# A change to a kernel

A Trainium2 kernel in raw Bass for eight cores. Each change is traced through the code before it is run; then its result is given, and at the end why.

## The inputs

From the reference program:

~~~python
kernel_name = 'mk_macaron_d1_jaxref_1024_4acb8f'
def setup_inputs(seed: int = 0):
    np.random.seed(seed)
    _w = jnp.asarray
    def _L0_attn_setup():
        import jax, jax.numpy as jnp
        import numpy as np
        N_HEADS = 16
        key = jax.random.key(seed)
        k1, k2 = jax.random.split(key)
        B, N, D = (2, 2048, 1024)
        hidden_states = jax.random.normal(k1, (B, N, D), dtype=jnp.float32)
        std = 0.02 / np.sqrt(2.0 * 24 * D)
        queries_weight = jax.random.normal(k2, (D, D), dtype=jnp.float32) * std
        return {'hidden_states': hidden_states, 'queries_weight': queries_weight}
    _L0_attn_in = _L0_attn_setup()
    def _L0_ffn_setup():
        import jax, jax.numpy as jnp
        import numpy as np
        B, N, D = (4, 2048, 1024)
        SPARSITY = 0.01
        key = jax.random.key(seed)
        k1, k2, k3 = jax.random.split(key, 3)
        x = jax.random.normal(k1, (B, N, D), dtype=jnp.float32)
        spatial = jax.random.normal(k2, (D, D), dtype=jnp.float32) * 0.02
        freq = jnp.fft.fft(spatial, axis=-1)
        k = int(D * SPARSITY)
        mag = jnp.abs(freq)
        kth = jax.lax.top_k(mag, k)[0][:, -1:]
        w_sparse = jnp.where(mag >= kth, freq, 0.0 + 0j)
        bias = jax.random.normal(k3, (D,), dtype=jnp.float32) * 0.01
        return {'x': x, 'w_freq_real': jnp.real(w_sparse).astype(jnp.float32), 'w_freq_imag': jnp.imag(w_sparse).astype(jnp.float32), 'bias': bias}
    _L0_ffn_in = _L0_ffn_setup()
    _d = {
        "L0_attn_hidden_states": _L0_attn_in["hidden_states"],
        "L0_attn_queries_weight": _L0_attn_in["queries_weight"],
        "L0_ffn_w_freq_real": _L0_ffn_in["w_freq_real"],
        "L0_ffn_w_freq_imag": _L0_ffn_in["w_freq_imag"],
        "L0_ffn_bias": _L0_ffn_in["bias"],
    }
    _x0 = _d["L0_attn_hidden_states"]
    _d["L0_attn_hidden_states"] = jax.random.normal(jax.random.fold_in(jax.random.key(seed), 1), (8, 4096, 1024), dtype=_x0.dtype)
    del _x0
    return _d
~~~

## The kernel

This version passes the check below. Parts that the changes do not touch are left out, as marked.

~~~python
import contextlib
import numpy as np
import concourse.bass as bass
import concourse.mybir as mybir
from concourse.bass_utils import run_bass_kernel_spmd
F32 = mybir.dt.float32
F16 = mybir.dt.float16
F32R = mybir.dt.float32r
BF16 = mybir.dt.bfloat16
AF = mybir.ActivationFunctionType
ALU = mybir.AluOpType
AX = mybir.AxisListType
D = 1024
T = 4096
NG = T // 128
NP = NG // 2
NH = 16
EPS = 1e-5
# ... lines 19 to 24 stand in the diff
for _P in range(NP):
    if _P:
        RING.append((3, 2 * _P - 1))
    if _P < NP - 1:
        RING += [(1, 2 * _P + 2), (1, 2 * _P + 3)]
    RING.append((3, 2 * _P))
RING.append((3, NG - 1))
RPOS = {item: i for i, item in enumerate(RING)}
def build_program():
    nc = bass.Bass("TRN2", target_bir_lowering=False)
    d_x = nc.dram_tensor("x", [T, D], F32, kind="ExternalInput")
    d_wq = nc.dram_tensor("wq", [D, D], F32, kind="ExternalInput")
    d_wra = nc.dram_tensor("wra", [512, D], F32, kind="ExternalInput")
    d_wrb = nc.dram_tensor("wrb", [512, D], F32, kind="ExternalInput")
    d_wia = nc.dram_tensor("wia", [512, D], F32, kind="ExternalInput")
    d_wib = nc.dram_tensor("wib", [512, D], F32, kind="ExternalInput")
    d_bias = nc.dram_tensor("bias", [D], F32, kind="ExternalInput")
    d_tab = nc.dram_tensor("tab", [D, 512], F32, kind="ExternalInput")
    d_mask = nc.dram_tensor("mask128", [128, 128], F32, kind="ExternalInput")
    d_id = nc.dram_tensor("ident", [128, 128], F32, kind="ExternalInput")
    d_out = nc.dram_tensor("out", [T, D], F32, kind="ExternalOutput")
    with contextlib.ExitStack() as S0:
        E0 = S0.enter_context
        with contextlib.ExitStack() as S2:
            ps_all = S2.enter_context(nc.psum_tensor("ps_all", [128, 4096], F32))
        ps_T = E0(nc.psum_tensor("ps_T", [128, 1024], F32))
        ps_A = [E0(nc.psum_tensor("ps_A0", [128, 1024], F32)),
                E0(nc.psum_tensor("ps_A1", [128, 1024], F32))]
        ps_S = E0(nc.psum_tensor("ps_S", [128, 512], F32))
        def sem(name):
            return E0(nc.semaphore(name))
# ... lines 56 to 74 left out
        m_mf = sem("m_mf")
# ... lines 76 to 87 left out
        m_sz = sem("m_sz")
        m_dx = [sem("m_dx%d" % i) for i in range(NSLOT)]
        m_do = [sem("m_do%d" % i) for i in range(NSLOT)]
        m_bn = {k: sem("m_bn%d" % k) for k in (1, 2, 3)}
        m_mv = {k: sem("m_mv%d" % k) for k in (1, 2, 3)}
        m_ve = {k: sem("m_ve%d" % k) for k in (1, 2, 3)}
        m_rs = {k: sem("m_rs%d" % k) for k in (1, 2, 3)}
        m_n = {k: sem("m_n%d" % k) for k in (1, 2, 3)}
        m_b = {k: sem("m_b%d" % k) for k in (1, 3)}
# ... lines 97 to 112 stand in the diff
        gq = E0(nc.sbuf_tensor("gq", [128, 16], F32))
        sexp = E0(nc.sbuf_tensor("sexp", [128, 2], F32))
        snv = E0(nc.sbuf_tensor("snv", [128, 2], F32))
# ... lines 116 to 122 stand in the diff
        with contextlib.ExitStack() as S1:
            E1 = S1.enter_context
            tst = E1(nc.sbuf_tensor("tst", [128, 4096], F32))
# ... lines 126 to 128 left out
            tV = E1(nc.sbuf_tensor("tV", [128, 4096], F32R))
            gX = E1(nc.sbuf_tensor("gX", [128, 8192], F32R))
            gY = E1(nc.sbuf_tensor("gY", [128, 8192], F32R))
            uX = [E1(nc.sbuf_tensor("uX0", [128, 4096], F32R))]
            uY = [E1(nc.sbuf_tensor("uY0", [128, 4096], F32R))]
# ... lines 134 to 138 left out
            uY.append(E1(nc.sbuf_tensor("uY1", [128, 4096], F32R)))
            vc = E1(nc.sbuf_tensor("vc", [128, 1024], F32))
            vt = E1(nc.sbuf_tensor("vt", [128, 2048], F32))
        nA = [E0(nc.sbuf_tensor("nA%d" % j, [128, 1024], F32)) for j in range(2)]
        R = [E0(nc.sbuf_tensor("R%d" % j, [128, 1024], F32)) for j in range(2)]
        with contextlib.ExitStack() as S1:
            wqA = S1.enter_context(nc.sbuf_tensor("wqA", [128, 4096], F32))
        R += [E0(nc.sbuf_tensor("R%d" % j, [128, 1024], F32)) for j in range(2, NSLOT)]
        with contextlib.ExitStack() as S1:
# ... lines 148 to 164 stand in the diff
        wQY = E0(nc.sbuf_tensor("wQY", [128, 8192], F16))
        pU = [E0(nc.sbuf_tensor("pU%d" % j, [128, 1024], F16)) for j in range(2)]
        E0(nc.sbuf_tensor("pad3", [128, 1024], F32))
        pV = [E0(nc.sbuf_tensor("pV%d" % j, [128, 1024], F16)) for j in range(2)]
        sbias = E0(nc.sbuf_tensor("sbias", [128, 1024], F32))
        pU.append(E0(nc.sbuf_tensor("pU2", [128, 1024], F16)))
        pV.append(E0(nc.sbuf_tensor("pV2", [128, 1024], F16)))
        block = E0(nc.Block())
        def tile128(buf, ob, j):
            return buf[:, 1024 * ob + 128 * j:1024 * ob + 128 * (j + 1)]
# ... lines 175 to 178 left out
        def sc_(m, i):
            return scal[:, 6 * m + i:6 * m + i + 1]
        def sy_load(sy, g):
            sy.dma_start(R[g % NSLOT][:, :], d_x[128 * g:128 * (g + 1), :]
                         ).then_inc(m_dx[g % NSLOT], 16)
        @block.sync
        def _(sy):
# ... lines 186 to 221 left out
            for g in range(NG):
                sy.wait_ge(m_e[3], g + 1)
                sy.dma_start(d_out[128 * g:128 * (g + 1), :], R[g % NSLOT][:, :]
                             ).then_inc(m_do[g % NSLOT], 16)
                if g + NSLOT < NG:
                    sy.wait_ge(m_do[g % NSLOT], 16 * (g // NSLOT + 1))
                    sy_load(sy, g + NSLOT)
            for s in range(NSLOT):
                sy.wait_ge(m_do[s], 16 * len(range(s, NG, NSLOT)))
            sy.wait_ge(m_dsm, 32)
            sy.wait_ge(m_dbias, 16)
        def gp_scales(gp, m, undo):
            gp.wait_ge(m_nv, m + 1)
            gp.tensor_scalar(sc_(m, 5), snv[:, m:m + 1], TINY, None,
                             op0=ALU.add).then_inc(m_sc[m], 1)
            gp.wait_ge(m_sc[m], 1)
            gp.tensor_tensor(sc_(m, 0), sc_(m, 5), sexp[:, 0:1], op=ALU.pow).then_inc(m_sc[m], 1)
            gp.tensor_tensor(sc_(m, 1), sc_(m, 5), sexp[:, 1:2], op=ALU.pow).then_inc(m_sc[m], 1)
            gp.wait_ge(m_sc[m], 3)
            gp.tensor_scalar(sc_(m, 2), sc_(m, 0), WS * (SPH - 1.0), None,
                             op0=ALU.mult).then_inc(m_sc[m], 1)
            gp.tensor_scalar(sc_(m, 3), sc_(m, 0), WS * SPH, None,
                             op0=ALU.mult).then_inc(m_sc[m], 1)
            gp.tensor_scalar(sc_(m, 4), sc_(m, 1), undo / WS, None,
                             op0=ALU.mult).then_inc(m_sc[m], 1)
        def gp_rstd(gp, k, g):
            gp.wait_ge(m_mv[k], g + 1)
# ... lines 249 to 256 stand in the diff
            r = R[g % NSLOT]
            gp.wait_ge(m_n[k], g + 1)
            gp.tensor_tensor(r[:, :], r[:, :], sbias[:, :], op=ALU.add).then_inc(m_b[k], 1)
        @block.gpsimd
        def _(gp):
            gp.memset(s_ones[:, :], 1.0).then_inc(m_ones, 1)
            gp.memset(sexp[:, 0:1], -0.5).then_inc(m_exp, 1)
            gp.memset(sexp[:, 1:2], 0.5).then_inc(m_exp, 1)
            gp.wait_ge(m_exp, 2)
# ... lines 266 to 272 stand in the diff
            gp.wait_ge(m_bh, 1)
            gp_bias(gp, 1, 0)
# ... lines 275 to 281 stand in the diff
                    gp_bias(gp, 3, 2 * P - 1)
                if P < NP:
                    gp_rstd(gp, 2, 2 * P)
                    gp_rstd(gp, 2, 2 * P + 1)
                if P < NP - 1:
# ... lines 287 to 290 left out
                if P < NP:
                    gp_rstd(gp, 3, 2 * P)
                    gp_bias(gp, 3, 2 * P)
        def pe_transpose(pe, k, g, src):
            pe.wait_ge(m_n[k], g + 1)
            for i in range(8):
                last = pe.matmul(ps_T[:, 128 * i:128 * (i + 1)], src[:, 128 * i:128 * (i + 1)],
                                 sid[:, :], is_transpose=True,
                                 start=(i % 4 == 0), stop=(i % 4 == 3))
            last.then_inc(m_t[k], 1)
# ... lines 301 to 308 stand in the diff
            for kb in range(8):
                for h in range(2):
                    pe.matmul(ps_A[a][:, 512 * h:512 * (h + 1)], u[:, 128 * kb:128 * (kb + 1)],
                              wMX[:, 1024 * kb + 512 * h:1024 * kb + 512 * (h + 1)],
                              start=(kb == 0), stop=False)
            pe.wait_ge(m_pv[k], g + 1)
            for kb in range(8):
                for h in range(2):
                    last = pe.matmul(ps_A[a][:, 512 * h:512 * (h + 1)],
                                     v[:, 128 * kb:128 * (kb + 1)],
# ... lines 319 to 385 stand in the diff
                pe.wait_ge(m_tu, y + 1)
                pe.wait_ge(m_tv, y + 1)
                pe.wait_ge(m_gx, 4 * y + 4)
                pe.wait_ge(m_gy, 4 * y + 4)
                for b in range(8):
# ... lines 391 to 393 left out
                    for r in range(4 * y, 4 * y + 4):
                        pe.matmul(bank(b), tile128(gX, r, b), tU[:, 512 * r:512 * (r + 1)],
                                  start=(r == 4 * y), stop=False)
                        last = pe.matmul(bank(b), tile128(gY, r, b),
                                         tV[:, 512 * r:512 * (r + 1)],
                                         start=False, stop=(r == 4 * y + 3))
                    last.then_inc(m_u, 1)
# ... lines 401 to 406 left out
            for at in range(4):
# ... lines 408 to 411 left out
                for n, (x, y) in enumerate(((0, 0), (1, 0), (0, 1), (1, 1))):
                    b = bank(4 * (at % 2) + n)
                    for r in range(4 * y, 4 * y + 4):
# ... lines 415 to 417 left out
                        last = pe.matmul(b, uY[x][:, a0:a0 + 128], tV[:, 512 * r:512 * (r + 1)],
                                         start=False, stop=(r == 4 * y + 3))
                last.then_inc(m_v, 1)
# ... lines 421 to 423 left out
            pe.matmul(ps_A[0][:, 0:8], s_ones[:, :], gq[:, 8:16], start=True,
                      stop=True).then_inc(m_nm, 1)
            pe_transpose(pe, 1, 0, nA[0])
            pe_t_read(pe, 1, 0)
            pe_transpose(pe, 1, 1, nA[1])
            pe.wait_ge(m_nv, 2)
            pe.wait_ge(m_vt, 8)
            pe.wait_ge(m_mx, 8)
            pe.wait_ge(m_my, 8)
            for P in range(NP + 1):
# ... lines 434 to 440 stand in the diff
                    pe_transpose(pe, 3, a + 1, nA[1])
                if P < NP:
                    if P:
                        pe.wait_ge(m_e[2], a1)
                    pe_ffn(pe, 1, a1 + 1, 1)
                    if P:
                        pe_t_read(pe, 3, a + 1)
                    else:
                        pe_t_read(pe, 1, 1)
                    pe_transpose(pe, 2, a1, n2[0])
                if P:
# ... lines 452 to 458 stand in the diff
                    pe_transpose(pe, 2, a1 + 1, n2[1])
                if P:
                    if P < NP:
                        pe.wait_ge(m_e[1], a1 + 2)
# ... lines 463 to 516 stand in the diff
                kk, gg = RING[i - 3]
                se.wait_ge(m_f[kk], gg + 1)
            se.activation(pU[i % 3][:, :], ps_T[:, :], AF.Copy,
                          scale=1.0 / SPH).then_inc(m_pu[k], 1)
        def sc_query(se, P, b):
# ... lines 522 to 538 stand in the diff
            se.wait_ge(m_act, 1)
            for y in range(2):
                se.wait_ge(m_dtab, 32)
                se.activation(tU[:, 2048 * y:2048 * (y + 1)], tst[:, 2048 * y:2048 * (y + 1)],
                              AF.Copy, scale=1.0 / SPL).then_inc(m_tu, 1)
            for t in range(4):
                y, m = t // 2, t % 2
                for n, sem_g in enumerate((m_gc, m_gs)):
                    r = 4 * y + 2 * n + m
                    se.wait_ge(sem_g, 3 * (t + 1))
                    se.activation(gX[:, 1024 * r:1024 * (r + 1)],
                                  gf[:, 1024 * n:1024 * (n + 1)], AF.Copy,
                                  scale=SPL - 1.0).then_inc(m_gx, 1)
# ... lines 552 to 554 left out
                    se.activation(vc[:, :], gf[:, 1024 * n:1024 * (n + 1)], AF.Square,
                                  accum_out=gq[:, i:i + 1]).then_inc(m_gq, 1)
            for i in range(16):
# ... lines 558 to 561 left out
                se.activation(uX[x][:, 512 * b:512 * (b + 1)], bank(b), AF.Copy,
                              scale=SPL - 1.0).then_inc(m_ux, 1)
            se.wait_ge(m_dq[0], 64)
            for j in range(4):
                se.activation(wqA[:, 1024 * j:1024 * (j + 1)], wqA[:, 1024 * j:1024 * (j + 1)],
                              AF.Square, accum_out=gq[:, 8 + j:9 + j]).then_inc(m_qq, 1)
            for at in range(4):
# ... lines 569 to 575 left out
                if at == 1:
                    se.wait_ge(m_dq[1], 64)
                    for j in range(4, 8):
                        if j > 4:
                            se.wait_ge(m_qq, j)
                        se.activation(wMX[:, 7168:8192].bitcast(BF16),
                                      wqA[:, 1024 * (j - 4):1024 * (j - 3)], AF.Square,
                                      accum_out=gq[:, 8 + j:9 + j]).then_inc(m_qq, 1)
                se.wait_ge(m_sc[0], 6)
                for n in range(2):
# ... lines 586 to 589 left out
                    se.activation(wMX[:, 1024 * ab:1024 * (ab + 1)],
                                  mst[at % 2][:, 1024 * n:1024 * (n + 1)],
                                  AF.Copy, scale=sc_(0, 2)).then_inc(m_mx, 1)
            sc_round(se, 1, 0)
            sc_round(se, 1, 1)
            se.wait_ge(m_sc[1], 6)
            for j in (4, 5, 6, 7, 0, 1, 2, 3):
                if j == 0:
                    se.wait_ge(m_dq[2], 64)
                se.activation(wQX[:, 1024 * j:1024 * (j + 1)], wqsrc(j),
                              AF.Copy, scale=sc_(1, 2)).then_inc(m_qx, 1)
# ... lines 601 to 608 stand in the diff
                    sc_round(se, 1, a2)
                if P < NP:
                    sc_query(se, P, 0)
                    sc_query(se, P, 1)
                if P < NP - 1:
# ... lines 614 to 644 stand in the diff
                q0 = 128 * (g % 2)
                t3 = ps_T[:, :].rearrange("p (f q) -> p f q", q=128)
                u3 = qU[:, :].rearrange("p (f q) -> p f q", q=256)
                v3 = qV[:, :].rearrange("p (f q) -> p f q", q=256)
# ... lines 649 to 654 stand in the diff
                                    ps_T[:, :], op0=ALU.mult,
                                    op1=ALU.add).then_inc(m_pv[k], 1)
        def ve_ffn(ve, k, g, a):
# ... lines 658 to 678 stand in the diff
                ve.wait_ge(m_tu, y + 1)
                ve.scalar_tensor_tensor(tV[:, 2048 * y:2048 * (y + 1)],
                                        tU[:, 2048 * y:2048 * (y + 1)].bitcast(F32), 1.0 - SPL,
                                        tst[:, 2048 * y:2048 * (y + 1)], op0=ALU.mult,
                                        op1=ALU.add).then_inc(m_tv, 1)
            for t in range(4):
# ... lines 685 to 692 left out
                ve.tensor_tensor(f_re, re_a, re_b, op=ALU.add).then_inc(m_fold, 1)
                ve.tensor_tensor(f_im, im_a, im_b, op=ALU.add).then_inc(m_fold, 1)
                ve.wait_ge(m_fold, nf + 2)
                ve.tensor_tensor(re_a, re_a, re_b, op=ALU.subtract).then_inc(m_fold, 1)
                ve.tensor_tensor(im_a, im_a, im_b, op=ALU.subtract).then_inc(m_fold, 1)
# ... lines 698 to 710 left out
                for n, (sem_g, p_c, p_s) in enumerate(((m_gc, f_re, f_im), (m_gs, im_a, re_a))):
# ... lines 712 to 714 left out
                    ve.tensor_tensor(g4[:, :, 0, :], c3[:, 0, :, :], c3[:, 1, :, :],
                                     op=ALU.add).then_inc(sem_g, 1)
                    if n == 0:
                        ve.tensor_tensor(g4[:, :, 1, :], s3[:, 1, :, :], s3[:, 0, :, :],
                                         op=ALU.subtract).then_inc(sem_g, 1)
                    else:
                        ve.tensor_tensor(g4[:, :, 1, :], s3[:, 0, :, :], s3[:, 1, :, :],
                                         op=ALU.subtract).then_inc(sem_g, 1)
                    ve.wait_ge(sem_g, 3 * t + 2)
                    ve.tensor_tensor(gf[:, 1024 * n + 256:1024 * n + 257], p_c[:, 0:1],
                                     p_c[:, 512:513], op=ALU.subtract).then_inc(sem_g, 1)
                    ve.wait_ge(sem_g, 3 * t + 3)
                for n in range(2):
                    r = 4 * (t // 2) + 2 * n + t % 2
                    ve.wait_ge(m_gx, 2 * t + n + 1)
                    ve.scalar_tensor_tensor(gY[:, 1024 * r:1024 * (r + 1)],
                                            gf[:, 1024 * n:1024 * (n + 1)], SPL,
                                            gX[:, 1024 * r:1024 * (r + 1)].bitcast(F32),
                                            op0=ALU.mult, op1=ALU.subtract).then_inc(m_gy, 1)
            for i in range(16):
                x, b = i // 8, i % 8
                ve.wait_ge(m_ux, i + 1)
                ve.scalar_tensor_tensor(uY[x][:, 512 * b:512 * (b + 1)], bank(b), SPL,
                                        uX[x][:, 512 * b:512 * (b + 1)].bitcast(F32),
                                        op0=ALU.mult, op1=ALU.subtract).then_inc(m_uy, 1)
            ve.wait_ge(m_nm, 1)
# ... lines 741 to 747 stand in the diff
                b0 = 2048 * (at % 2)
                v3 = ps_all[:, b0:b0 + 1024].rearrange("p (x c) -> p x c", x=2)
# ... lines 750 to 755 left out
                ve.tensor_tensor(t4[:, :, 0, :], v3, c3, op=ALU.add).then_inc(m_vt, 1)
                ve.tensor_tensor(t4[:, :, 1, :], v3, c3, op=ALU.subtract).then_inc(m_vt, 1)
# ... lines 758 to 761 left out
                ve.tensor_tensor(m2[:, 0:1024], vt[:, 0:1024], vt[:, 1024:2048],
                                 op=ALU.add).then_inc(m_mf, 1)
                ve.tensor_tensor(m2[:, 1024:2048], vt[:, 0:1024], vt[:, 1024:2048],
                                 op=ALU.subtract).then_inc(m_mf, 1)
                for n in range(2):
# ... lines 767 to 770 left out
                    ve.scalar_tensor_tensor(wMY[:, 1024 * ab:1024 * (ab + 1)],
                                            m2[:, 1024 * n:1024 * (n + 1)], sc_(0, 3),
                                            wMX[:, 1024 * ab:1024 * (ab + 1)],
                                            op0=ALU.mult, op1=ALU.subtract).then_inc(m_my, 1)
            ve.wait_ge(m_nm, 2)
            ve.tensor_reduce(snv[:, 1:2], ps_A[0][:, 0:8], axis=AX.X,
                             op=ALU.add).then_inc(m_nv, 1)
            ve_rest(ve, 1, 0)
            ve_rest(ve, 1, 1)
            for i, j in enumerate((4, 5, 6, 7, 0, 1, 2, 3)):
# ... lines 781 to 786 left out
                ve.scalar_tensor_tensor(wQY[:, 1024 * j:1024 * (j + 1)], wqsrc(j), sc_(1, 3),
                                        wQX[:, 1024 * j:1024 * (j + 1)],
                                        op0=ALU.mult, op1=ALU.subtract).then_inc(m_qy, 1)
            ve.wait_ge(m_dsm, 32)
            for P in range(NP + 1):
# ... lines 792 to 820 stand in the diff
                        ve.wait_ge(m_t[1], 1)
                    ve_norm(ve, 1, a2, nA[0])
# ... lines 823 to 826 left out
                    ve_norm(ve, 1, b2, nA[1])
                if P:
                    ve_ffn(ve, 3, a, 0)
                if P < NP:
                    ve_rest(ve, 2, b1)
                if P:
# ... lines 833 to 851 stand in the diff
    if "mask" not in _DFT_CACHE:
        even, odd, a = np.arange(0, 512, 2), np.arange(1, 512, 2), np.arange(512)
        rows = []
        for ks in (even, odd):
            ang = (2.0 * np.pi / D) * np.mod(np.outer(ks, a), D)
            rows += [np.cos(ang), np.sin(ang)]
        sign = 1.0 - 2.0 * (a % 2)
        rows[0][0], rows[1][0] = (1.0 + sign) / 2, (1.0 - sign) / 2
        _DFT_CACHE["tab"] = (np.concatenate(rows, 0) / 32.0).astype(np.float32)
# ... lines 861 to 864 left out
def kernel(L0_attn_hidden_states, L0_attn_queries_weight,
# ... lines 866 to 870 left out
    bias = np.ascontiguousarray(np.asarray(L0_ffn_bias, dtype=np.float32))
# ... lines 872 to 892 left out
~~~

## The check

Each version is built for the chip and then run in the instruction-level simulator with its race detector on. The run must end, and the outputs must be finite and agree with the reference within bounds. A version can fail by a data race, a semaphore race, a deadlock, NaN or inf, wrong values, a read of memory that it has not written, or a refusal by the build. The simulator fills memory that was never written with NaN and refuses most reads of bytes that still belong to an earlier tile.

## Change 1, to the kernel above

~~~diff
--- before.py
+++ after.py
@@ -19,6 +19,7 @@
 SPL = 128.0
 SPH = 80.0
 WS = 256.0
+QK = 1.0 / 512.0
 TINY = 1e-36
 NSLOT = 6
 RING = [(1, 0), (1, 1)]
@@ -97,16 +98,23 @@
         m_t = {k: sem("m_t%d" % k) for k in (1, 2, 3)}
         m_pu = {k: sem("m_pu%d" % k) for k in (1, 2, 3)}
         m_pv = {k: sem("m_pv%d" % k) for k in (1, 2, 3)}
-        m_k = sem("m_k")
+        m_vu = sem("m_vu")
+        m_vv = sem("m_vv")
         m_f = {k: sem("m_f%d" % k) for k in (1, 3)}
         m_e = {k: sem("m_e%d" % k) for k in (1, 2, 3)}
         m_q = sem("m_q")
-        m_qe = sem("m_qe")
+        m_px = sem("m_px")
+        m_py = sem("m_py")
         m_s = sem("m_s")
         m_ma = sem("m_ma")
+        m_ax = sem("m_ax")
+        m_ay = sem("m_ay")
         m_st = sem("m_st")
-        m_stc = sem("m_stc")
+        m_su = sem("m_su")
+        m_sv = sem("m_sv")
+        m_in = sem("m_in")
         m_o = sem("m_o")
+        m_mu = {k: sem("m_mu%d" % k) for k in (2, 3)}
         s_ones = E0(nc.sbuf_tensor("s_ones", [128, 128], F32))
         smask = E0(nc.sbuf_tensor("smask", [128, 128], F32))
         sid = E0(nc.sbuf_tensor("sid", [128, 128], F32))
@@ -116,7 +124,7 @@
         scal = E0(nc.sbuf_tensor("scal", [128, 12], F32))
         bnst = {k: [E0(nc.sbuf_tensor("bnst%d%d" % (k, j), [128, 12], F32)) for j in range(2)]
                 for k in (1, 2, 3)}
-        mv = {k: [E0(nc.sbuf_tensor("mv%d%d" % (k, j), [128, 2], F32)) for j in range(2)]
+        mv = {k: [E0(nc.sbuf_tensor("mv%d%d" % (k, j), [128, 4], F32)) for j in range(2)]
               for k in (1, 2, 3)}
         rstd = {k: [E0(nc.sbuf_tensor("rstd%d%d" % (k, j), [128, 2], F32)) for j in range(2)]
                 for k in (1, 2, 3)}
@@ -148,17 +156,22 @@
             wqB = S1.enter_context(nc.sbuf_tensor("wqB", [128, 4096], F32))
         qU = E0(nc.sbuf_tensor("qU", [128, 2048], F16))
         qV = E0(nc.sbuf_tensor("qV", [128, 2048], F16))
-        E0(nc.sbuf_tensor("pad0", [128, 1024], F32))
-        sK = E0(nc.sbuf_tensor("sK", [128, 2048], F32))
-        sQ = E0(nc.sbuf_tensor("sQ", [128, 2048], F32))
-        sS = E0(nc.sbuf_tensor("sS", [128, 1024], F32))
+        sqj = E0(nc.sbuf_tensor("sqj", [128, 1024], F32))
+        qX = E0(nc.sbuf_tensor("qX", [128, 2048], F16))
+        qY = E0(nc.sbuf_tensor("qY", [128, 2048], F16))
+        sX = [E0(nc.sbuf_tensor("sX%d" % j, [128, 2048], F16)) for j in range(2)]
+        sY = [E0(nc.sbuf_tensor("sY%d" % j, [128, 2048], F16)) for j in range(2)]
         wMX = E0(nc.sbuf_tensor("wMX", [128, 8192], F16))
-        E0(nc.sbuf_tensor("pad1", [128, 4096], F32))
+        vU = [E0(nc.sbuf_tensor("vU%d" % j, [128, 1024], F16)) for j in range(2)]
+        vV = [E0(nc.sbuf_tensor("vV%d" % j, [128, 1024], F16)) for j in range(2)]
+        sU = E0(nc.sbuf_tensor("sU", [128, 1024], F16))
+        sV = E0(nc.sbuf_tensor("sV", [128, 1024], F16))
+        E0(nc.sbuf_tensor("pad1", [128, 1024], F32))
         wMY = E0(nc.sbuf_tensor("wMY", [128, 8192], F16))
         with contextlib.ExitStack() as S1:
             mst = [S1.enter_context(nc.sbuf_tensor("mst%d" % j, [128, 2048], F32))
                    for j in range(2)]
-        sc = E0(nc.sbuf_tensor("sc", [128, 2048], F32))
+        sM = [E0(nc.sbuf_tensor("sM%d" % j, [128, 1024], F32)) for j in range(2)]
         n2 = [E0(nc.sbuf_tensor("n2%d" % j, [128, 1024], F32)) for j in range(2)]
         wQX = E0(nc.sbuf_tensor("wQX", [128, 8192], F16))
         E0(nc.sbuf_tensor("pad2", [128, 4096], F32))
@@ -249,8 +262,12 @@
             if g >= 2:
                 gp.wait_ge(m_n[k], g - 1)
             r2 = rstd[k][g % 2]
-            gp.tensor_scalar(r2[:, 0:1], mv[k][g % 2][:, 1:2], EPS, None,
-                             op0=ALU.add).then_inc(m_ve[k], 1)
+            if k == 1:
+                gp.tensor_scalar(r2[:, 0:1], mv[k][g % 2][:, 1:2], EPS, None,
+                                 op0=ALU.add).then_inc(m_ve[k], 1)
+            else:
+                gp.tensor_scalar(r2[:, 0:1], mv[k][g % 2][:, 2:3], 1.0 / D, EPS,
+                                 op0=ALU.mult, op1=ALU.add).then_inc(m_ve[k], 1)
             gp.wait_ge(m_ve[k], g + 1)
             gp.tensor_tensor(r2[:, 1:2], r2[:, 0:1], sexp[:, 0:1], op=ALU.pow).then_inc(m_rs[k], 1)
         def gp_bias(gp, k, g):
@@ -266,7 +283,7 @@
             gp_rstd(gp, 1, 0)
             gp_rstd(gp, 1, 1)
             gp_scales(gp, 0, 0.5)
-            gp_scales(gp, 1, 1.0)
+            gp_scales(gp, 1, 1.0 / QK)
             gp.wait_ge(m_dbias, 16)
             gp.tensor_scalar(sbias[:, :], sbias[:, :], 0.5, None,
                              op0=ALU.mult).then_inc(m_bh, 1)
@@ -275,7 +292,8 @@
             gp_bias(gp, 1, 1)
             gp.wait_ge(m_qx, 8)
             gp.wait_ge(m_qy, 8)
-            gp.memset(sS[:, :], 0.0).then_inc(m_sz, 1)
+            gp.memset(sU[:, :], 0.0).then_inc(m_sz, 1)
+            gp.memset(sV[:, :], 0.0).then_inc(m_sz, 1)
             for P in range(NP + 1):
                 if P:
                     gp_rstd(gp, 3, 2 * P - 1)
@@ -301,8 +319,6 @@
         def pe_t_read(pe, k, g):
             pe.wait_ge(m_pu[k], g + 1)
             pe.wait_ge(m_pv[k], g + 1)
-            if k == 2:
-                pe.wait_ge(m_k, g + 1)
         def pe_ffn(pe, k, g, a):
             u, v = pU[RPOS[k, g] % 3], pV[RPOS[k, g] % 3]
             pe.wait_ge(m_pu[k], g + 1)
@@ -319,67 +335,73 @@
                                      wMY[:, 1024 * kb + 512 * h:1024 * kb + 512 * (h + 1)],
                                      start=False, stop=(kb == 7))
             last.then_inc(m_f[k], 1)
-        def pe_query(pe, P, half):
-            for b in range(4):
-                ob = 4 * half + b
-                slot = ps_A[half][:, 256 * b:256 * (b + 1)]
+        def pe_query(pe, P, blocks):
+            for ob in blocks:
+                slot = ps_A[ob // 4][:, 256 * (ob % 4):256 * (ob % 4 + 1)]
                 for kb in range(8):
                     pe.matmul(slot, tile128(wQX, kb, ob), qU[:, 256 * kb:256 * (kb + 1)],
                               start=(kb == 0), stop=False)
-                if half == 0 and b == 0:
-                    pe.wait_ge(m_pv[2], 2 * P + 2)
                 for kb in range(8):
                     last = pe.matmul(slot, tile128(wQY, kb, ob), qV[:, 256 * kb:256 * (kb + 1)],
                                      start=False, stop=(kb == 7))
-                if b % 2:
+                if ob % 2:
                     last.then_inc(m_q, 1)
-        def pe_attention(pe, g):
+        def pe_score(pe, g, w):
             P, j = g // 2, g % 2
-            for w in range(2):
-                dst = (ps_T, ps_A[0])[w]
-                if w and j:
-                    pe.wait_ge(m_ma, 2 * g)
-                for p in range(4 * w, 4 * w + 4):
-                    pe.wait_ge(m_qe, 4 * P + p // 2 + 1)
+            dst = (ps_T, ps_A[0])[w]
+            pe.wait_ge(m_px, 4 * P + 2 * w + 2)
+            pe.wait_ge(m_py, 4 * P + 2 * w + 2)
+            for p in range(4 * w, 4 * w + 4):
+                t0 = 256 * p + 128 * j
+                for n, (kk, qq) in enumerate(((qU, qX), (qV, qY))):
                     for half in range(2):
-                        t0 = 256 * p + 128 * j
                         c0 = 512 * half + 128 * (p % 4)
-                        last = pe.matmul(dst[:, c0:c0 + 128],
-                                         sK[64 * half:64 * half + 64, t0:t0 + 128],
-                                         sQ[64 * half:64 * half + 64, t0:t0 + 128],
-                                         start=(p % 4 == 0), stop=(p % 4 == 3),
-                                         tile_position=(64 * half, 0))
-                last.then_inc(m_s, 1)
-            if j:
-                pe.wait_ge(m_e[2], g)
+                        rows = slice(64 * half, 64 * half + 64)
+                        last = pe.matmul(dst[:, c0:c0 + 128], kk[rows, t0:t0 + 128],
+                                         qq[rows, t0:t0 + 128],
+                                         start=(p % 4 == 0 and n == 0), stop=(p % 4 == 3 and n == 1),
+                                         tile_position=(64 * half, 0), skip_group_check=True)
+            last.then_inc(m_s, 1)
+        def pe_inter(pe, g):
+            j = g % 2
+            pe.wait_ge(m_su, 2 * g)
+            pe.wait_ge(m_sv, 2 * g)
+            for p in range(8):
+                t0 = 256 * p + 128 * j
+                for n, (qq, ss) in enumerate(((qX, sU), (qY, sV))):
+                    last = pe.matmul(ps_A[1][:, 128 * p:128 * (p + 1)], qq[:, t0:t0 + 128],
+                                     ss[:, 128 * p:128 * (p + 1)],
+                                     start=(p % 4 == 0 and n == 0), stop=False,
+                                     skip_group_check=True)
+            last.then_inc(m_in, 1)
+        def pe_state(pe, g):
+            v = n2[g % 2]
             if g:
-                pe.wait_ge(m_stc, 2 * g)
-                for p in range(8):
-                    pe.matmul(ps_A[1][:, 128 * p:128 * (p + 1)],
-                              sQ[:, 256 * p + 128 * j:256 * p + 128 * j + 128],
-                              sS[:, 128 * p:128 * (p + 1)],
-                              start=(p % 4 == 0), stop=False, skip_group_check=True)
-            v = n2[g % 2]
-            if g < NG - 1:
-                for h in range(NH):
-                    p, half = h // 2, h % 2
-                    last = pe.matmul(ps_S[64 * half:64 * half + 64, 64 * p:64 * p + 64],
-                                     v[:, 64 * h:64 * h + 64], v[:, 64 * h:64 * h + 64],
-                                     start=(g == 0 and h < 2), stop=True,
-                                     skip_group_check=not (g == 0 and h == 0),
-                                     tile_position=(0, 64 * half))
-                last.then_inc(m_st, 1)
-            for w in range(2):
-                pe.wait_ge(m_ma, 2 * g + w + 1)
-                for p in range(4 * w, 4 * w + 4):
-                    for half in range(2):
-                        h = 2 * p + half
-                        c0 = 1024 * w + 512 * half + 128 * (p % 4)
-                        last = pe.matmul(ps_A[1][:, 64 * h:64 * h + 64], sc[:, c0:c0 + 128],
-                                         v[:, 64 * h:64 * h + 64],
-                                         start=(g == 0 and h % 8 == 0), stop=(h % 8 == 7),
-                                         skip_group_check=True)
-            last.then_inc(m_o, 1)
+                pe.wait_ge(m_su, 2 * g)
+                pe.wait_ge(m_sv, 2 * g)
+            for h in range(NH):
+                p, half = h // 2, h % 2
+                last = pe.matmul(ps_S[64 * half:64 * half + 64, 64 * p:64 * p + 64],
+                                 v[:, 64 * h:64 * h + 64], v[:, 64 * h:64 * h + 64],
+                                 start=(g == 0 and h < 2), stop=True,
+                                 skip_group_check=not (g == 0 and h == 0),
+                                 tile_position=(0, 64 * half))
+            last.then_inc(m_st, 1)
+        def pe_value(pe, g, w):
+            j = g % 2
+            pe.wait_ge(m_vv, g + 1)
+            pe.wait_ge(m_ay, 4 * (g // 2) + 2 * w + j + 1)
+            for p in range(4 * w, 4 * w + 4):
+                for half in range(2):
+                    h = 2 * p + half
+                    c0 = 1024 * w + 512 * half + 128 * (p % 4)
+                    for n, (aa, vv) in enumerate(((sX, vU), (sY, vV))):
+                        last = pe.matmul(ps_A[1][:, 64 * h:64 * h + 64], aa[j][:, c0:c0 + 128],
+                                         vv[j][:, 64 * h:64 * h + 64],
+                                         start=(g == 0 and h % 8 == 0 and n == 0),
+                                         stop=(h % 8 == 7 and n == 1), skip_group_check=True)
+            if w:
+                last.then_inc(m_o, 1)
         @block.tensor
         def _(pe):
             for y in range(2):
@@ -434,7 +456,7 @@
                 a, a1, a2 = 2 * P - 2, 2 * P, 2 * P + 2
                 if P < NP:
                     if P:
-                        pe.wait_ge(m_ma, 2 * a1)
+                        pe.wait_ge(m_ma, 4 * P)
                     pe_ffn(pe, 1, a1, 0)
                 if P:
                     pe_t_read(pe, 3, a)
@@ -452,7 +474,7 @@
                     if P < NP:
                         pe.wait_ge(m_e[1], a1 + 1)
                     else:
-                        pe.wait_ge(m_ma, 2 * a1)
+                        pe.wait_ge(m_ma, 4 * P)
                     pe_ffn(pe, 3, a, 0)
                 if P < NP:
                     pe_t_read(pe, 2, a1)
@@ -463,54 +485,64 @@
                     else:
                         pe.wait_ge(m_e[2], a1)
                     pe_ffn(pe, 3, a + 1, 1)
-                if P < NP - 1:
+                if P < NP:
                     pe_t_read(pe, 2, a1 + 1)
-                    pe_transpose(pe, 1, a2, nA[0])
-                if P < NP:
+                    if P < NP - 1:
+                        pe_transpose(pe, 1, a2, nA[0])
                     if P == 0:
                         pe.wait_ge(m_qx, 8)
                         pe.wait_ge(m_qy, 8)
-                    pe.wait_ge(m_pu[2], a1 + 2)
                     if P:
                         pe.wait_ge(m_e[3], a + 1)
                     else:
                         pe.wait_ge(m_e[1], 1)
-                    pe_query(pe, P, 0)
-                if P < NP - 1:
-                    pe_t_read(pe, 1, a2)
-                    pe_transpose(pe, 1, a2 + 1, nA[1])
-                if P < NP:
+                    pe_query(pe, P, range(0, 4))
+                    if P < NP - 1:
+                        pe_t_read(pe, 1, a2)
+                        pe_transpose(pe, 1, a2 + 1, nA[1])
                     if P:
                         pe.wait_ge(m_e[3], a + 2)
                     else:
                         pe.wait_ge(m_e[1], 2)
-                    pe_query(pe, P, 1)
+                    pe_query(pe, P, range(4, 6))
                     if P < NP - 1:
                         pe_t_read(pe, 1, a2 + 1)
-                    else:
-                        pe_t_read(pe, 2, a1 + 1)
-                    pe_attention(pe, a1)
-                    pe.wait_ge(m_ma, 2 * a1 + 2)
-                    pe_attention(pe, a1 + 1)
-                    pe.wait_ge(m_ma, 2 * a1 + 3)
+                    pe_score(pe, a1, 0)
+                    pe_query(pe, P, range(6, 8))
+                    pe.wait_ge(m_ma, 4 * P + 1)
+                    pe_score(pe, a1 + 1, 0)
+                    pe_state(pe, a1)
+                    pe_score(pe, a1, 1)
+                    if P:
+                        pe_inter(pe, a1)
+                    pe_value(pe, a1, 0)
+                    pe_value(pe, a1, 1)
+                    pe.wait_ge(m_ma, 4 * P + 3)
+                    pe_score(pe, a1 + 1, 1)
+                    if P < NP - 1:
+                        pe_state(pe, a1 + 1)
+                    pe.wait_ge(m_e[2], a1 + 1)
+                    pe_inter(pe, a1 + 1)
+                    pe_value(pe, a1 + 1, 0)
+                    pe_value(pe, a1 + 1, 1)
                     pe_transpose(pe, 3, a1, nA[0])
         def sc_round(se, k, g):
             se.wait_ge(m_t[k], g + 1)
             if k == 2:
                 t3 = ps_T[:, :].rearrange("p (f q) -> p f q", q=128)
                 u3 = qU[:, :].rearrange("p (f q) -> p f q", q=256)
-                k3 = sK[:, :].rearrange("p (f q) -> p f q", q=256)
                 q0 = 128 * (g % 2)
                 if g >= 2:
                     se.wait_ge(m_q, 4 * (g // 2))
+                    se.wait_ge(m_s, 4 * (g // 2))
                 else:
                     se.wait_ge(m_qy, 8)
                 se.activation(u3[:, :, q0:q0 + 128], t3, AF.Copy,
                               scale=1.0 / SPH).then_inc(m_pu[2], 1)
                 if g >= 2:
-                    se.wait_ge(m_s, 4 * (g // 2))
-                se.wait_ge(m_pv[2], g + 1)
-                se.activation(k3[:, :, q0:q0 + 128], t3, AF.Copy).then_inc(m_k, 1)
+                    se.wait_ge(m_o, g - 1)
+                se.activation(vU[g % 2][:, :], n2[g % 2][:, :], AF.Copy,
+                              scale=1.0 / SPH).then_inc(m_vu, 1)
                 return
             i = RPOS[k, g]
             if i >= 3:
@@ -522,17 +554,35 @@
             se.wait_ge(m_q, 4 * P + b + 1)
             if P:
                 se.wait_ge(m_o, 2 * P)
-            se.activation(sQ[:, 512 * b:512 * (b + 1)],
+            se.activation(qX[:, 512 * b:512 * (b + 1)],
                           ps_A[b // 2][:, 512 * (b % 2):512 * (b % 2 + 1)], AF.Copy,
-                          scale=sc_(1, 4)).then_inc(m_qe, 1)
+                          scale=QK * (SPH - 1.0)).then_inc(m_px, 1)
+        def sc_score(se, g, w):
+            n = 4 * (g // 2) + 2 * w + g % 2
+            se.wait_ge(m_ma, n + 1)
+            if g >= 2:
+                se.wait_ge(m_o, g - 1)
+            se.activation(sX[g % 2][:, 1024 * w:1024 * (w + 1)], sM[n % 2][:, :], AF.Copy,
+                          scale=SPH - 1.0).then_inc(m_ax, 1)
         def sc_state(se, g):
             se.wait_ge(m_st, g + 1)
-            s4 = sS[:, :].rearrange("p (f h c) -> p f h c", h=2, c=64)
+            if g:
+                se.wait_ge(m_in, g)
+            s4 = sU[:, :].rearrange("p (f h c) -> p f h c", h=2, c=64)
             for half in range(2):
                 rows = slice(64 * half, 64 * half + 64)
                 se.activation(s4[rows, :, half, :],
                               ps_S[rows, :].rearrange("p (f c) -> p f c", c=64),
-                              AF.Copy).then_inc(m_stc, 1)
+                              AF.Copy, scale=1.0 / SPH).then_inc(m_su, 1)
+        def sc_var(se, k, g):
+            m = mv[k][g % 2]
+            se.wait_ge(m_e[k - 1], g + 1)
+            if g >= 2:
+                se.wait_ge(m_n[k], g - 1)
+            se.activation(m[:, 1:2], m[:, 0:1], AF.Copy, scale=-1.0 / D).then_inc(m_mu[k], 1)
+            se.wait_ge(m_mu[k], g + 1)
+            se.activation(sqj[:, :], R[g % NSLOT][:, :], AF.Square, bias=m[:, 1:2],
+                          accum_out=m[:, 2:3]).then_inc(m_mv[k], 1)
         @block.scalar
         def _(se):
             se.preload_act_table(AF.Square).then_inc(m_act, 1)
@@ -601,8 +651,12 @@
             for P in range(NP + 1):
                 a1, a2 = 2 * P, 2 * P + 2
                 if P:
+                    sc_var(se, 3, a1 - 1)
+                    sc_round(se, 3, a1 - 2)
                     sc_round(se, 3, a1 - 1)
                 if P < NP:
+                    sc_var(se, 2, a1)
+                    sc_var(se, 2, a1 + 1)
                     sc_round(se, 2, a1)
                     sc_round(se, 2, a1 + 1)
                 if P < NP - 1:
@@ -614,31 +668,38 @@
                     sc_round(se, 1, a2 + 1)
                 if P < NP:
                     sc_query(se, P, 2)
+                    sc_score(se, a1, 0)
                     sc_query(se, P, 3)
                     if P == 0:
-                        se.wait_ge(m_sz, 1)
+                        se.wait_ge(m_sz, 2)
+                    sc_score(se, a1 + 1, 0)
+                    sc_score(se, a1, 1)
                     sc_state(se, a1)
+                    sc_var(se, 3, a1)
+                    sc_score(se, a1 + 1, 1)
                     if P < NP - 1:
                         sc_state(se, a1 + 1)
-                    sc_round(se, 3, a1)
-        def ve_stats(ve, k, g):
-            r, st = R[g % NSLOT], bnst[k][g % 2]
-            if k == 1:
-                ve.wait_ge(m_dx[g % NSLOT], 16 * (g // NSLOT + 1))
-            else:
-                ve.wait_ge(m_e[k - 1], g + 1)
+        def ve_stats(ve, g):
+            r, st = R[g % NSLOT], bnst[1][g % 2]
+            ve.wait_ge(m_dx[g % NSLOT], 16 * (g // NSLOT + 1))
             for h in range(2):
                 ve.bn_stats(st[:, 6 * h:6 * h + 6], r[:, 512 * h:512 * (h + 1)]
-                            ).then_inc(m_bn[k], 1)
-            ve.wait_ge(m_bn[k], 2 * g + 2)
-            ve.bn_aggr(mv[k][g % 2][:, :], st[:, :].rearrange("p (c s) -> p c s", s=6)
-                       ).then_inc(m_mv[k], 1)
+                            ).then_inc(m_bn[1], 1)
+            ve.wait_ge(m_bn[1], 2 * g + 2)
+            ve.bn_aggr(mv[1][g % 2][:, 0:2], st[:, :].rearrange("p (c s) -> p c s", s=6)
+                       ).then_inc(m_mv[1], 1)
         def ve_norm(ve, k, g, dst):
             ve.wait_ge(m_mv[k], g + 1)
             ve.wait_ge(m_rs[k], g + 1)
-            ve.tensor_scalar(dst[:, :], R[g % NSLOT][:, :], mv[k][g % 2][:, 0:1],
-                             rstd[k][g % 2][:, 1:2], op0=ALU.subtract,
-                             op1=ALU.mult).then_inc(m_n[k], 1)
+            m = mv[k][g % 2]
+            if k == 1:
+                ve.tensor_scalar(dst[:, :], R[g % NSLOT][:, :], m[:, 0:1],
+                                 rstd[k][g % 2][:, 1:2], op0=ALU.subtract,
+                                 op1=ALU.mult).then_inc(m_n[k], 1)
+            else:
+                ve.tensor_scalar(dst[:, :], R[g % NSLOT][:, :], m[:, 1:2],
+                                 rstd[k][g % 2][:, 1:2], op0=ALU.add,
+                                 op1=ALU.mult).then_inc(m_n[k], 1)
         def ve_rest(ve, k, g):
             ve.wait_ge(m_pu[k], g + 1)
             if k == 2:
@@ -649,6 +710,10 @@
                 ve.scalar_tensor_tensor(v3[:, :, q0:q0 + 128],
                                         u3[:, :, q0:q0 + 128], 1.0 - SPH, t3,
                                         op0=ALU.mult, op1=ALU.add).then_inc(m_pv[2], 1)
+                ve.wait_ge(m_vu, g + 1)
+                ve.scalar_tensor_tensor(vV[g % 2][:, :], vU[g % 2][:, :], 1.0 - SPH,
+                                        n2[g % 2][:, :], op0=ALU.mult,
+                                        op1=ALU.add).then_inc(m_vv, 1)
                 return
             i = RPOS[k, g] % 3
             ve.scalar_tensor_tensor(pV[i][:, :], pU[i][:, :], 1.0 - SPH,
@@ -658,21 +723,56 @@
             r = R[g % NSLOT]
             ve.wait_ge(m_b[k], g + 1)
             ve.wait_ge(m_f[k], g + 1)
-            ve.scalar_tensor_tensor(r[:, :], ps_A[a][:, :], sc_(0, 4), r[:, :], op0=ALU.mult,
-                                    op1=ALU.add).then_inc(m_e[k], 1)
+            if k == 1:
+                if g >= 2:
+                    ve.wait_ge(m_mu[2], g - 1)
+                ve.scalar_tensor_tensor(r[:, :], ps_A[a][:, :], sc_(0, 4), r[:, :], op0=ALU.mult,
+                                        op1=ALU.add, accum_out=mv[2][g % 2][:, 0:1]
+                                        ).then_inc(m_e[1], 1)
+            else:
+                ve.scalar_tensor_tensor(r[:, :], ps_A[a][:, :], sc_(0, 4), r[:, :], op0=ALU.mult,
+                                        op1=ALU.add).then_inc(m_e[3], 1)
+        def ve_query(ve, P, b):
+            ve.wait_ge(m_px, 4 * P + b + 1)
+            ve.scalar_tensor_tensor(qY[:, 512 * b:512 * (b + 1)],
+                                    ps_A[b // 2][:, 512 * (b % 2):512 * (b % 2 + 1)], QK * SPH,
+                                    qX[:, 512 * b:512 * (b + 1)], op0=ALU.mult,
+                                    op1=ALU.subtract).then_inc(m_py, 1)
         def ve_mask(ve, g, w):
             src = (ps_T, ps_A[0])[w]
-            if g:
-                ve.wait_ge(m_o, g)
-            ve.wait_ge(m_s, 2 * g + w + 1)
-            ve.tensor_tensor(sc[:, 1024 * w:1024 * (w + 1)].rearrange("p (h q) -> p h q", q=128),
+            n = 4 * (g // 2) + 2 * w + g % 2
+            ve.wait_ge(m_s, n + 1)
+            if n >= 2:
+                ve.wait_ge(m_ax, n - 1)
+                ve.wait_ge(m_ay, n - 1)
+            ve.tensor_tensor(sM[n % 2][:, :].rearrange("p (h q) -> p h q", q=128),
                              src[:, :].rearrange("p (h q) -> p h q", q=128),
                              smask[:, :].unsqueeze(1).broadcast_to([128, 8, 128]),
                              op=ALU.mult).then_inc(m_ma, 1)
+        def ve_score(ve, g, w):
+            n = 4 * (g // 2) + 2 * w + g % 2
+            ve.wait_ge(m_ma, n + 1)
+            ve.wait_ge(m_ax, n + 1)
+            ve.scalar_tensor_tensor(sY[g % 2][:, 1024 * w:1024 * (w + 1)], sM[n % 2][:, :], SPH,
+                                    sX[g % 2][:, 1024 * w:1024 * (w + 1)], op0=ALU.mult,
+                                    op1=ALU.subtract).then_inc(m_ay, 1)
+        def ve_state(ve, g):
+            u4 = sU[:, :].rearrange("p (f h c) -> p f h c", h=2, c=64)
+            v4 = sV[:, :].rearrange("p (f h c) -> p f h c", h=2, c=64)
+            for half in range(2):
+                rows = slice(64 * half, 64 * half + 64)
+                ve.wait_ge(m_su, 2 * g + half + 1)
+                ve.scalar_tensor_tensor(v4[rows, :, half, :], u4[rows, :, half, :], 1.0 - SPH,
+                                        ps_S[rows, :].rearrange("p (f c) -> p f c", c=64),
+                                        op0=ALU.mult, op1=ALU.add).then_inc(m_sv, 1)
         def ve_att(ve, g):
             r = R[g % NSLOT]
             ve.wait_ge(m_o, g + 1)
-            ve.tensor_tensor(r[:, :], ps_A[1][:, :], r[:, :], op=ALU.add).then_inc(m_e[2], 1)
+            if g >= 2:
+                ve.wait_ge(m_mu[3], g - 1)
+            ve.scalar_tensor_tensor(r[:, :], ps_A[1][:, :], sc_(1, 4), r[:, :], op0=ALU.mult,
+                                    op1=ALU.add, accum_out=mv[3][g % 2][:, 0:1]
+                                    ).then_inc(m_e[2], 1)
         @block.vector
         def _(ve):
             for y in range(2):
@@ -741,7 +841,7 @@
             ve.tensor_reduce(snv[:, 0:1], ps_all[:, 3584:3592], axis=AX.X,
                              op=ALU.add).then_inc(m_nv, 1)
             for g in range(2):
-                ve_stats(ve, 1, g)
+                ve_stats(ve, g)
             for g in range(2):
                 ve_norm(ve, 1, g, nA[g])
             for at in range(4):
@@ -792,29 +892,29 @@
                 a, b, a1, b1, a2, b2 = [2 * P - 2 + i for i in range(6)]
                 if P:
                     ve_att(ve, b)
-                    ve_stats(ve, 3, b)
                     ve_rest(ve, 3, a)
+                if P < NP - 1:
+                    ve_stats(ve, a2)
+                if P:
                     ve_norm(ve, 3, b, nA[1])
                 if P < NP:
                     ve_ffn(ve, 1, a1, 0)
-                    ve_stats(ve, 2, a1)
                 if P:
                     ve_rest(ve, 3, b)
+                if P < NP - 1:
+                    ve_stats(ve, b2)
                 if P < NP:
                     if P:
-                        ve.wait_ge(m_o, a1 - 1)
+                        ve.wait_ge(m_st, a1 - 1)
                     ve_norm(ve, 2, a1, n2[0])
                     ve_ffn(ve, 1, b1, 1)
-                    ve_stats(ve, 2, b1)
                     if P:
                         ve.wait_ge(m_q, 4 * P)
                     ve_rest(ve, 2, a1)
                     if P:
-                        ve.wait_ge(m_o, a1)
+                        ve.wait_ge(m_st, a1)
                     ve_norm(ve, 2, b1, n2[1])
                 if P < NP - 1:
-                    ve_stats(ve, 1, a2)
-                    ve_stats(ve, 1, b2)
                     if P:
                         ve.wait_ge(m_t[3], a + 1)
                     else:
@@ -833,19 +933,31 @@
                     ve_ffn(ve, 3, b, 1)
                 if P < NP - 1:
                     ve_rest(ve, 1, a2)
+                if P < NP:
+                    ve_query(ve, P, 0)
+                    ve_query(ve, P, 1)
+                if P < NP - 1:
                     ve_rest(ve, 1, b2)
                 if P < NP:
+                    ve_query(ve, P, 2)
                     ve_mask(ve, a1, 0)
+                    ve_score(ve, a1, 0)
+                    ve_query(ve, P, 3)
+                    ve_mask(ve, b1, 0)
                     ve_mask(ve, a1, 1)
+                    ve_score(ve, b1, 0)
+                    ve_score(ve, a1, 1)
+                    ve_state(ve, a1)
                     ve_att(ve, a1)
-                    ve_mask(ve, b1, 0)
                     ve_mask(ve, b1, 1)
-                    ve_stats(ve, 3, a1)
+                    ve_score(ve, b1, 1)
                     if P < NP - 1:
                         ve.wait_ge(m_t[1], a2 + 1)
                     else:
                         ve.wait_ge(m_t[3], a1 - 1)
                     ve_norm(ve, 3, a1, nA[0])
+                    if P < NP - 1:
+                        ve_state(ve, b1)
     return nc
 _DFT_CACHE = {}
 def _consts():
~~~

### Trace

1. The diff, hunk by hunk.
- Constant `QK`.
- Semaphores: `m_k`, `m_qe`, `m_stc` go; `m_vu/vv/px/py/ax/ay/su/sv/in/mu` come.
- `mv` tiles grow from 2 to 4 columns.
- SBUF list: `pad0`, `sK`, `sQ`, `sS` are replaced by `sqj`, `qX`, `qY`, `sX`, `sY`; part of `pad1` becomes `vU`, `vV`, `sU`, `sV`; `sc` becomes `sM`.
- GpSimd: variance from column 2; scale 1/QK; two memsets on `m_sz`.
- PE: `pe_query` by blocks; attention split into score, inter, state, value.
- ScalarE: fp16 halves, `sc_var`, `sc_score`, `sc_state`.
- VectorE: `ve_query`, `ve_score`, `ve_state`, row sums by `accum_out`, new order.

2. Score counters. `n = 4P + 2w + j` gives 4P, 4P+1, 4P+2, 4P+3 for (a1,0), (b1,0), (a1,1), (b1,1). PE issues scores in that order, VectorE masks and scores in that order, ScalarE `sc_score` likewise. `sM[n % 2]` is reused at n after `m_ax >= n-1` and `m_ay >= n-1`: at n=2 both want 1, which is item 0. The counters agree.

3. PSUM for scores. w=0 goes to `ps_T`; the second head group waits `m_ma >= 4P+1`. w=1 goes to `ps_A[0]` after `m_px` and `m_py >= 4P+4`, so all query banks are evacuated, `ps_A[1]` included, before `pe_inter(a1)` or `pe_value`. `pe_inter(a1+1)` follows `pe.wait_ge(m_e[2], a1 + 1)`. The Trainium skill's PSUM page demands separation by bank and quadrant, and these waits give it.

4. State. Could `sU` be overwritten while `pe_inter` reads it? `sc_state(g)` waits `m_in >= g`; `pe_inter` runs for g=1,2,3..., so the count g means inter(g) has finished. `sV` follows through `m_su >= 2g+half+1`. In `ps_S`, VectorE reads rows 0-63 while ScalarE reads rows 64-127: same bank, different quadrants, which the PSUM page allows. PE rewrites `ps_S` only after `m_sv >= 2g`.

5. Operand reuse. `qU` is rewritten after `m_q` and `m_s >= 4P`; `qX` after `m_o >= 2P`. `vU[g%2]` waits `m_o >= g-1`, and `vV` follows `m_vu`. `n2` is now guarded by `m_st`, plus `m_vu` and `m_vv`: ScalarE's read of `n2` precedes the later `m_vu` count. Nothing open here.

6. SBUF layout. Does any later tile move onto a set-up tile still in use? `nA` starts at the offset where `tst` started, since `S1` closes before it; call it 0, in KiB per partition.
Old: nA 0-8, R0-1 8-16, wqA and R2-5 16-32, wqB 32-48 with qU 32-36, qV 36-40, pad0 40-44, sK 44-52, sQ 52-60, sS 60-64, wMX 64-80, pad1 80-96, wMY 96-112, mst 112-128.
New: sqj 40-44, qX 44-48, qY 48-52, sX 52-60, sY 60-68, wMX 68-84, vU 84-88, vV 88-92, sU 92-94, sV 94-96, pad1 96-100, wMY 100-116, mst0 116-124, mst1 124-132.
The six tiles after `qV` take 28 KiB against 24, and the block from `vU` to `pad1` takes 16 as before. So everything from `wMX` on moves up by 4 KiB.

7. What lies at 128-132 during set-up? Lines 126-128 are left out, so the position must follow from the printed tiles. In order: tst, the omitted lines, tV (16), gX (32), gY (32), uX0 (16), uY0 (16). Let gX start at g; tV is g-16 to g, uX0 is g+64 to g+80, uY0 ends at g+96. In the `for at in range(4)` loop tV, uX and uY are read by PE while `wMX`, `wMY` and `mst` are written, so in the passing version those three avoid tV, uX0 and uY0.
Old mst ends at 128: either g+64 >= 128, or mst lies wholly after uY0, g+96 <= 112. The latter needs g <= 16, but tst and tV alone make g >= 32. So g >= 64.
Old wMX 64-80 must not touch tV: either g <= 64, or tV starts at 80 or later, g >= 96. With g = 96, uY0 ends at 192, and uY1, vc and vt add 28, giving 220 KiB, over the about 208 usable by the SBUF page. So g = 64, gX 64-96, gY 96-128, uX0 128-144.

8. New wMX 68-84 stays in gX and wMY 100-116 in gY, both dead by then. mst1 at 124-132, however, covers 128-132, the first 4 KiB of uX0: columns 0-1023, the r=0 and r=1 blocks. (The small growth of `mv` comes before both and does not move one against the other.)

9. Is the overlap ordered? At at=1 VectorE runs `ve.tensor_tensor(m2[:, 1024:2048], vt[:, 0:1024], vt[:, 1024:2048], op=ALU.subtract)`; with `mst[at % 2]` in use on the ScalarE side, m2 is mst1, and columns 1024:2048 are exactly bytes 128-132. PE at at=2 and at=3 still multiplies by the uX tiles for (x,y)=(0,0), r=0..3, as the printed uY lines show for the partner. PE's line for uX, and the waits of lines 408-411, are left out. VectorE at=1 needs only PE's at=1 result; alternating banks `4 * (at % 2)` exist so that PE's at=2 runs while VectorE works on at=1. Nothing in the diff adds a wait making that subtract follow PE's last uX read. Such a wait could not be in place for at=3 anyway: PE's at=3 reuses banks 4-7, which VectorE frees in at=1, just before the m2 write.

10. A second displacement: `sbias` moves from 188-192 to 192-196, and pU, pV and the wQ tiles by 4 too. The load of `sbias` waits in omitted sync lines, so no verdict is drawn from it. The end of the list is near 200 KiB plus a few small tiles, which fits.

11. Weighing. The new attention pipeline's counters hold together. The 4 KiB shift puts mst1 on live uX0: VectorE's at=1 write and PE's at=2/3 reads of the same bytes are unordered, met in set-up before any new main-loop code. A race report is expected first.

Verdict before the run: it fails with a data race (chance of passing: 13 in 100).

### Result

The version failed with a data race.

~~~text
RaceCondition: Single-core race (core 0)
WRITE(mst1) without proper synchronization with prior op READ(uX0) which is PE instruction #194, but this WRITE is only synchronized with PE instructions through #193.
Prior Instruction I-1078 :  PE Matmult out=[dt.float32@ps_all_set:[[4096, 128], [1, 512]]] in=[dt.float32r@tU_set:[[4096, 128], [1, 512]], dt.float32r@uX0_set+256:[[4096, 128], [1, 128]]] start_tensor_calc=True stop_tensor_calc=False tile_size=(128, 128) tile_position=(0, 0) 
Current Instruction I-11490 : DVE TensorTensor out=[dt.float32@mst1_set+1024:[[2048, 128], [1, 1024]]] in=[dt.float32@vt_set:[[2048, 128], [1, 1024]], dt.float32@vt_set+1024:[[2048, 128], [1, 1024]]] op=AluOpType.subtract  update:S[m_mf]++1
~~~

## Trying a fix

Steps 6 to 9 found this fault: I-11490, DVE's subtract into mst1+1024, is the write; I-1078, PE read #194 of uX0+256, is unordered, since synchronization stops at #193. Exchanging sqj with pad1, both 4 KiB, restores every later offset.

~~~diff
--- before.py
+++ after.py
@@ -157,5 +157,4 @@
         qU = E0(nc.sbuf_tensor("qU", [128, 2048], F16))
         qV = E0(nc.sbuf_tensor("qV", [128, 2048], F16))
-        sqj = E0(nc.sbuf_tensor("sqj", [128, 1024], F32))
         qX = E0(nc.sbuf_tensor("qX", [128, 2048], F16))
         qY = E0(nc.sbuf_tensor("qY", [128, 2048], F16))
@@ -167,5 +166,5 @@
         sU = E0(nc.sbuf_tensor("sU", [128, 1024], F16))
         sV = E0(nc.sbuf_tensor("sV", [128, 1024], F16))
-        E0(nc.sbuf_tensor("pad1", [128, 1024], F32))
+        sqj = E0(nc.sbuf_tensor("sqj", [128, 1024], F32))
         wMY = E0(nc.sbuf_tensor("wMY", [128, 8192], F16))
         with contextlib.ExitStack() as S1:
~~~

Offsets become wMX 64-80, sqj 92-96, wMY 96-112 and mst 112-128, so mst1 ends where uX0 starts, and sbias returns to 188-192. sqj lands in gX, dead before its first Square; each later Square follows a wait on m_mu, whose producer comes after the previous Square. The count chains of the new loop look closed. The remaining risk is a main-loop or numerical fault that the set-up race hid, which weighs less than the repair. Chance of passing: 85 in 100.

The patched version passed the check.

The run confirms that the exchange removes the shared bytes and that neither the new main loop nor its values fail the check; the patched version was not run on a chip. The patch cures the fault. It adds no wait and keeps the whole new pipeline, giving up only 4 KiB of unused padding. Placing `sqj` over dead `gX` rests partly on step 7's positions for left-out tiles.

## Why change 1 failed

When two engines use the same bytes and one of them writes, waits must order the two accesses, or the tiles must not share the bytes. Here `mst1` and `uX0` shared 4 KiB and no wait ordered the write after the read; this follows from the code's layout and the message. Before the change the same subtract ran without such a wait, and what protected it was the address alone: `mst1` ended at 128, where `uX0` began. The Trainium skill's architecture page calls unsynchronized access to the same memory a real hazard, so a chip could read overwritten `uX0` values; this was not run on one.

The trace in hindsight. The verdict before the run was right. Steps 6 to 9 decided it. Steps 7 to 9 worked round left-out lines (other set-up tiles, the `uX` matmul, PE's waits, the naming of `m2`); the message supplies the matmul and `mst1`.

Step 3, "the second head group waits", is false: `m_ma >= 4P+1` precedes `pe_score(pe, a1 + 1, 0)`, the next token tile with the same `w`. Step 9, "Such a wait could not be in place for at=3 anyway", is false: the printed `vt` operations read the banks before the `m2` write, so a wait between them need not form a cycle.

Step 6, "The six tiles after `qV`", miscounts: the new list has seven tiles there (`sqj`, `qX`, `qY`, two `sX`, two `sY`), though its 28 KiB is right.

Step 10's doubt over `sbias` is not tested by the failure; the patched version puts it back at 188-192.

To carry over. When a change resizes tiles in a stack-like SBUF layout, add up every later tile's bytes against set-up tiles from closed scopes that are still being read or written. Where padding is meant to hold the later offsets in place, check that it shrinks by the full growth and that it stands before the tiles that must not move.
